# A change to a kernel

A Trainium2 kernel in raw Bass. Each change is traced through the code before it is run; then its result is given, and at the end why.

## The inputs

The reference program's inputs, by name, type and shape:

~~~text
L0_attn_inputs: float32 [1, 2048, 1024]
L0_attn_conv_w: float32 [3, 1024, 768]
L0_attn_conv_b: float32 [768]
L0_attn_wq: float32 [256, 16, 64]
L0_attn_bq: float32 [16, 64]
L0_attn_wk: float32 [256, 16, 64]
L0_attn_bk: float32 [16, 64]
L0_attn_wv: float32 [256, 16, 64]
L0_attn_bv: float32 [16, 64]
L0_attn_wo: float32 [16, 64, 256]
L0_attn_bo: float32 [256]
L0_attn_proj_w: float32 [256, 1024]
L0_attn_proj_b: float32 [1024]
L0_ffn_weight: float32 [1024, 1024]
L0_ffn_bias: float32 [1024]
L0_ffn_gate_w: float32 [8, 1024]
L0_ffn_in_channel_scale: float32 [8, 1024]
L0_ffn_out_channel_scale: float32 [8, 1024]
~~~

## The kernel

This version passes the check below. Parts that the changes do not touch are left out, as marked.

~~~python
from collections import namedtuple
from contextlib import ExitStack
import concourse.bass as bass
from concourse import mybir
F32 = mybir.dt.float32
F32R = mybir.dt.float32r
ALU = mybir.AluOpType
ACT = mybir.ActivationFunctionType
AX = mybir.AxisListType
P = 128
T = 2048
D = 1024
KD = D // P
E = 8
QROWS = 32
W = 256
WC = W // P
NCH = 3 * WC
TAPS = 3
H = 16
DH = 64
HE = H * DH
KH = HE // P
EPS = 1e-5
MASKED = -8e9
SCALE = 0.125
HALF = 512
FTOK = 256
FT = FTOK // P
NG = T // FTOK
PIECES = [[], [0], [1], [2, 3]]
def wait(eng, sem, value):
    if not isinstance(value, int) or value > 0:
        eng.wait_ge(sem, value)
def group_loop(eng, body):
    for g in range(NG):
        body(g, g % 2)
def first_round(g):
    return isinstance(g, int) and g == 0
def early(g):
    return isinstance(g, int) and g < 2
def late(g):
    return isinstance(g, int) and g == NG - 1
def exists(g):
    return not isinstance(g, int) or 0 <= g < NG
def halves(cols):
    middle = (cols.start + cols.stop) // 2
    return slice(cols.start, middle), slice(middle, cols.stop)
SET_UP = ("first_loaded", "gate_loaded", "bias_loaded", "scales_loaded", "rows_zeroed", "adder_scales", "bias_halved", "w_signed",
          "w_loaded0", "w_loaded1", "w_loaded2", "w_loaded3")
# ... lines 51 to 58 left out
def feed_forward(nc, sems, set_up, turn, src, dst, w_t, bias, gate_t, ics, ocs, ident, X, conv, sb, banks):
    tag = f"f{turn + 1}"
    def sem(name):
        return sems.enter_context(nc.semaphore(f"{tag}_{name}"))
# ... lines 63 to 123 left out
    def by_two(g):
        return isinstance(g, int) and g >= NG - 2
    def normed_bank(g, c):
        return p_t if by_two(g) and c % 2 else p_n
    def normed_planes(g, c):
        return normed_bank(g, c)[:].rearrange("p (k s m) -> p k s m", k=4, s=4)
    def plane_part(g, c, planes):
        return Xp[:, c % 2 * 4:c % 2 * 4 + 4, planes, bass.ds(g * (FTOK // 4) + (c // 2 * 32 + 1), 32)]
    def scale_bank(g, k):
        if first_round(g):
            return (p_s[:, 0, :], p_s[:, 1, :], p_n[:], p_t[:])[k % 4]
        return p_s[:, k % 2, :]
    def sync(sp):
        def load_x(g, p):
            if isinstance(g, int) and g in (2, 3):
                sp.wait_ge(t_full, 4 * g - 4)
            sp.dma_start(xin[:, p], srcv[g]).then_inc(x_loaded[p], 16)
        def load_tiles():
            sp.dma_start(xin[:, 0, 0, :], srcv[0][:, 0, :]).then_inc(first_loaded, 16)
            sp.dma_start(xin[:, 0, 1, :], srcv[0][:, 1, :]).then_inc(x_loaded[0], 16)
        def load_gate():
            sp.wait_ge(rows_zeroed, 1 + 2 * turn)
            sp.dma_start(gateT[:, 0:KD * E].rearrange("p (k e) -> p k e", e=E),
                         gate_t.rearrange("(k p) e -> p k e", p=P)).then_inc(gate_loaded, 16)
        def load_scales():
            sp.wait_ge(rows_zeroed, 2 + 2 * turn)
            for q in range(4):
                for rows, scales in zip(scale_rows, (ics, ocs)):
                    sp.dma_start(rows[32 * q:32 * q + E, :], scales).then_inc(scales_loaded, 16)
        def load_w(s):
            sp.dma_start(w_raw[:, 2 * s:2 * s + 2, :], wv[s]).then_inc(w_loaded[s], 16)
        def load_bias():
            sp.dma_start(hbias[:], bias.partition_broadcast(P)).then_inc(bias_loaded, 16)
        def load_res(g, t):
            if first_round(g):
                sp.wait_ge(adder_scales, 9 + 9 * turn)
            sp.dma_start(res[:, t, :], srcv[g][:, t, :]).then_inc(res_loaded[t], 16)
        def store(g, p):
            sp.wait_ge(y_done, 4 * g + 4)
            sp.dma_start(dstv[g], y[:, p]).then_inc(y_stored[p], 16)
# ... lines 164 to 178 left out
        def stored():
            for count in y_stored:
                sp.wait_ge(count, 16 * (NG // 2) + 1)
        return SyncSteps(load_x, load_tiles, load_gate, load_scales, load_w, load_bias, load_res, store, stored, body)
    def pool(pool):
        def zero_gate():
            pool.memset(gateT[:], 0.0).then_inc(rows_zeroed, 1)
        def zero_scales():
            pool.memset(scale_rows[0], 0.0)
            pool.memset(scale_rows[1], 0.0).then_inc(rows_zeroed, 1)
        def set_half():
            pool.memset(minus_half[:], -0.5).then_inc(consts, 1)
        def zero_routing():
            pool.memset(rt4[:], 0.0).then_inc(consts, 1)
            if X is not None:
                pool.memset(Xp[:, :, :, 0:1], 0.0).then_inc(consts, 1)
                pool.memset(Xp[:, :, :, ROW - 1:ROW], 0.0).then_inc(consts, 1)
        def halve_bias():
            pool.wait_ge(bias_loaded, 16 + 16 * turn)
            for half in halves(slice(0, D)):
                for part in halves(half):
                    last = pool.tensor_scalar(hbias[:, part], hbias[:, part], 0.5, None, ALU.mult)
            last.then_inc(bias_halved, 1)
        def power(g):
            if first_round(g):
                pool.wait_ge(consts, 1)
            wait(pool, x_normed, g)
            pool.wait_ge(ln_var, g + 1)
            pool.tensor_tensor(rstd[:], vpe[:], minus_half[:], ALU.pow).then_inc(ln_rstd, 1)
        def differences(g):
            quads = bass.ds(g * (FTOK // 4) + 1, FTOK // 4)
            pool.wait_ge(n_copied, 4 * g + 5)
            for to, of in ((2, 0), (3, 1)):
                for k in (slice(0, KD // 2), slice(KD // 2, KD)):
                    last = pool.tensor_tensor(Xp[:, k, to, quads], Xp[:, k, to, quads], Xp[:, k, of, quads], ALU.subtract)
            last.then_inc(differenced, 1)
        def body(g, p):
# ... lines 216 to 219 left out
            for q in range(4):
                t, h = q // 2, slice(q % 2 * HALF, q % 2 * HALF + HALF)
                pool.wait_ge(res_loaded[t], 16 * g + 16)
                for part in halves(h):
# ... lines 224 to 244 left out
    def vector(dve):
        def start():
            started = y_stored + ([n_full, n_copied, n_rstd, y_normed] if X is not None else [])
            for n, count in enumerate(started):
                dve.memset(start_cells[:, n:n + 1], 0.0).then_inc(count, 1)
        def constants():
            dve.tensor_reduce(four_to_one[:], ident[:].rearrange("p (q r) -> p r q", q=4)[:, 0:E, :], AX.X, ALU.add).then_inc(adder_scales, 1)
            for q in range(4):
                dve.memset(minus_low[32 * q:32 * q + 32, :], -1.0 if q % 2 else 0.0).then_inc(adder_scales, 1)
# ... lines 254 to 266 left out
        def mean_var(g):
            dve.wait_ge(ln_stats, g + 1)
            dve.memset(wait_cell[:], 0.0)
            for t in range(FT):
                last = dve.bn_aggr(mv[:, t, :], st6[:, t])
            last.then_inc(ln_mean, 1)
            dve.wait_ge(ln_mean, g + 1)
            wait(dve, ln_rstd, g)
            dve.tensor_scalar(vpe[:], mv[:, :, 1], EPS, None, ALU.add).then_inc(ln_var, 1)
        def stats(g, p):
            for t in range(FT):
                tile_stats(g, p, t)
            mean_var(g)
        def normalise_tile(g, p, t):
            dve.wait_ge(ln_rstd, g + 1)
            done = dve.tensor_scalar(xin[:, p, t, :], xin[:, p, t, :], mv[:, t, 0:1], rstd[:, t:t + 1], ALU.subtract, ALU.mult)
            if t == FT - 1:
                done.then_inc(x_normed, 1)
        def normalise(g, p):
            for t in range(FT):
                normalise_tile(g, p, t)
        def scale_parts(n):
            rows, high, out = scale_rows[n], rounded[n], (ics3, ocs3)[n]
            dve.wait_ge(consts, 2)
            dve.wait_ge(adder_scales, 5 + 2 * n + 9 * turn)
            dve.wait_ge(scales_loaded, 128 + 128 * turn)
            dve.tensor_copy(high[:], rows).then_inc(adder_scales, 1)
            dve.wait_ge(adder_scales, 6 + 2 * n + 9 * turn)
            dve.scalar_tensor_tensor(out[:], high[:].bitcast(F32), minus_low[:, 0:1], rows, ALU.mult,
                                     ALU.add).then_inc(adder_scales, 1)
        def softmax_begin(g):
            log = p_r[:, 0:FT * E].rearrange("p (t e) -> p t e", t=FT)
            dve.wait_ge(lt_full, g + 1)
            wait(dve, r_full, g)
            dve.tensor_reduce(r_max[:], log, AX.X, ALU.max).then_inc(sm_step, 1)
            dve.wait_ge(sm_step, 6 * g + 1)
            dve.tensor_tensor(r_exp[:], log, r_max[:].unsqueeze(2).broadcast_to([P, FT, E]),
                              ALU.subtract).then_inc(sm_step, 1)
        def softmax_end(g):
# ... lines 306 to 309 left out
            dve.wait_ge(sm_step, 6 * g + 4)
            dve.tensor_tensor(r_exp[:], r_exp[:], r_max[:].unsqueeze(2).broadcast_to([P, FT, E]),
                              ALU.mult).then_inc(sm_step, 1)
            dve.wait_ge(sm_step, 6 * g + 5)
            dve.tensor_copy(r_hi[:], r_exp[:]).then_inc(sm_step, 1)
# ... lines 315 to 320 left out
        def softmax(g):
            softmax_begin(g)
            softmax_end(g)
        def scale(g, p, k):
            bank = scale_bank(g, k)
            dve.wait_ge(s_full, 8 * g + k + 1)
            dve.tensor_tensor(bank[:, FTOK:HALF], xT[p][:, k, :], bank[:, 0:FTOK], ALU.mult).then_inc(scaled, 1)
        def low(g, p, k):
            dve.wait_ge(hi_done, 8 * g + k + 1)
            wait(dve, m_full, 4 * g - 4)
            dve.tensor_tensor(a_lo[p][:, k, :], scale_bank(g, k)[:, FTOK:HALF], a_hi[p][:, k, :].bitcast(F32),
                              ALU.subtract).then_inc(lo_done, 1)
        def out_stats(g, p, t):
            dve.wait_ge(y_done, 4 * g + 2 * t + 2)
            if t == 0:
                wait(dve, y_normed, g + 1)
            for h in range(2):
                last = dve.bn_stats(nst6[:, t, h, :], y[:, p, t, h * HALF:h * HALF + HALF])
            if t == FT - 1:
                last.then_inc(n_stats, 1)
        def out_mean_var(g):
            dve.wait_ge(n_stats, g + 1)
            dve.memset(wait_cell[:], 0.0)
            for t in range(FT):
                last = dve.bn_aggr(nmv[:, t, :], nst6[:, t])
            last.then_inc(n_mean, 1)
            dve.wait_ge(n_mean, g + 1)
            wait(dve, n_rstd, g + 1)
            dve.tensor_scalar(nvpe[:], nmv[:, :, 1], EPS, None, ALU.add).then_inc(n_var, 1)
        def out_normalise(g, p, t):
            dve.wait_ge(n_rstd, g + 2)
            dve.wait_ge(y_stored[p], 8 * (g - p) + 17)
            done = dve.tensor_scalar(y[:, p, t, :], y[:, p, t, :], nmv[:, t, 0:1], nrstd[:, t:t + 1],
                                     ALU.subtract, ALU.mult)
            if t == FT - 1:
                done.then_inc(y_normed, 1)
        def last_stats(t):
            g, p = NG - 1, (NG - 1) % 2
# ... lines 359 to 369 left out
        def last_normalise(t):
            dve.wait_ge(n_rstd, NG + t + 1)
            dve.tensor_scalar(res[:, t, :], y[:, (NG - 1) % 2, t, :], nmv[:, t, 0:1], nrstd[:, t:t + 1],
                              ALU.subtract, ALU.mult).then_inc(y_normed, 1)
        def difference(g, c):
            dve.wait_ge(n_copied, 4 * g + c + 2)
            dve.tensor_tensor(plane_part(g, c, slice(2, 4)), normed_planes(g, c)[:, :, 2:4, :], plane_part(g, c, slice(0, 2)),
                              ALU.subtract).then_inc(n_differenced, 1)
        def body(g, p):
            for q in range(4):
# ... lines 380 to 432 left out
                dve.tensor_tensor(y[:, p, q // 2, q % 2 * HALF:q % 2 * HALF + HALF], p_m[:, q % 2, :],
                                  oscale[:, q % 2, :], ALU.mult).then_inc(m_scaled, 1)
        return VectorSteps(start, constants, tile_stats, mean_var, stats, normalise_tile, normalise, scale_parts,
                           softmax_begin, softmax_end, softmax, scale, low, None if X is None else last_stats, None if X is None else last_normalise,
                           None if X is None else difference, body)
    def scalar(act):
        def copy_t(g, p, q):
            act.wait_ge(t_full, 4 * g + q + 1)
            wait(act, scaled, 8 * g - 16 + 2 * q + 2)
            bank = p_n if early(g) and q % 2 else p_t
            act.copy(xT[p][:, 2 * q:2 * q + 2, :], bank[:].rearrange("p (k t) -> p k t", k=2)).then_inc(t_copied, 1)
        def copy_logits(g):
            act.wait_ge(l_full, g + 1)
            act.copy(logT[:], p_r[:, 0:FTOK]).then_inc(l_copied, 1)
        def exponent(g):
            act.wait_ge(sm_step, 6 * g + 2)
            act.activation(r_exp[:], r_exp[:], ACT.Exp).then_inc(sm_exp, 1)
        def copy_routing(g, p):
            act.wait_ge(r_full, g + 1)
            act.copy(rT[:, p, :], p_r[:, 0:FTOK]).then_inc(r_copied, 1)
        def high(g, p, k):
            act.wait_ge(scaled, 8 * g + k + 1)
            wait(act, m_full, 4 * g - 4)
            act.copy(a_hi[p][:, k, :], scale_bank(g, k)[:, FTOK:HALF]).then_inc(hi_done, 1)
        def sign_w(k):
            act.wait_ge(w_loaded[k // 2], 16 + 16 * turn)
            act.activation(wsign[:, k, :], w_raw[:, k, :], ACT.Sign).then_inc(w_signed, 1)
        def copy_normed(g, c):
            act.wait_ge(n_full, 4 * g + c + 2)
            planes = slice(0, 2) if by_two(g) else slice(0, 4)
            act.copy(plane_part(g, c, planes), normed_planes(g, c)[:, :, planes, :]).then_inc(n_copied, 1)
        def body(g, p):
# ... lines 465 to 493 left out
    def tensor(pe):
# ... lines 495 to 507 left out
        def logits(g, p):
            if first_round(g):
                pe.wait_ge(gate_loaded, 16 + 16 * turn)
            pe.wait_ge(t_copied, 4 * g + 4)
            wait(pe, r_copied, g)
            for k in range(KD):
                rows = slice(QROWS * (k % 4), QROWS * (k % 4) + QROWS)
                last = pe.matmul(p_r[rows, 0:FTOK], gateT[:, k * E:k * E + QROWS], xT[p][:, k, :], start=(k < 4), stop=(k >= KD - 4))
            last.then_inc(l_full, 1)
        def logits_back(g):
            if first_round(g):
                pe.wait_ge(adder_scales, 1 + 9 * turn)
            pe.wait_ge(l_copied, g + 1)
            for t in range(FT):
                last = pe.matmul(p_r[:, t * E:t * E + E], logT[:, t * P:t * P + P], four_to_one[:], start=True, stop=True)
            last.then_inc(lt_full, 1)
        def routing(g):
            pe.wait_ge(routing_ready, g + 1)
            for t in range(FT):
                last = pe.transpose(p_r[:, t * P:t * P + P], rt4[:, t, :], ident[:])
            last.then_inc(r_full, 1)
        def in_scale(g, p, k):
            pe.wait_ge(r_copied, g + 1)
            if first_round(g) and k == 0:
                pe.wait_ge(adder_scales, 7 + 9 * turn)
            if not first_round(g):
                wait(pe, lo_done, 8 * g + k - 1)
            elif k >= 2:
                wait(pe, lo_done, k - 3)
                pe.wait_ge(t_copied, 8)
            pe.matmul(scale_bank(g, k)[:, 0:FTOK], ics3[:, k * P:k * P + P], rT[:, p, :],
                      start=True, stop=True).then_inc(s_full, 1)
        def out_scale(g, p, q):
            wait(pe, o_copied, 4 * g + q)
            if first_round(g) and q == 0:
                pe.wait_ge(adder_scales, 9 + 9 * turn)
            pe.matmul(p_o[:], rT[:, p, q // 2 * P:q // 2 * P + P], ocs3[:, q % 2 * HALF:q % 2 * HALF + HALF],
                      start=True, stop=True).then_inc(o_full, 1)
# ... lines 546 to 612 left out
def first_phase(nc, block, sems, set_up, x, x1, w_t, bias, gate_t, ics, ocs, ident, X, conv, conv_banks):
    with ExitStack() as ctx:
        def sb(name, shape, dt=F32):
            if name == "w_raw":
                return nc.alloc_sbuf_tensor_at("f1_w_raw", shape, dt, offset=conv.at)
            return ctx.enter_context(nc.sbuf_tensor(f"f1_{name}", shape, dt))
        def ps(name, shape):
            return ctx.enter_context(nc.psum_tensor(f"f1_{name}", shape, F32))
# ... lines 621 to 646 left out
        def _(pool):
            f = first.pool(pool)
            f.zero_gate()
            f.zero_scales()
            f.set_half()
            f.zero_routing()
            f.power(0)
            f.power(1)
            f.power(2)
            f.halve_bias()
            group_loop(pool, f.body)
# ... lines 658 to 747 left out
ROW = QUADS4 + 2
KQ = KD // 2
STAGES = 3
RING = 3
PAIRS = STAGES * NCH * 2
ENTRIES = 2 * PAIRS
UNITS_C = STAGES * NCH
EARLY = (NG - 2) * (FTOK // 4)
def by_tile(planes):
    return planes.rearrange("p s (t m) -> p t s m", t=GT)
class Convolution:
    def __init__(self, nc, sems, at, conv_w):
        def sem(name):
            return sems.enter_context(nc.semaphore(f"c_{name}"))
        def sb(name, shape, dt=F32, offset=None):
            size = 4
            for n in shape[1:]:
                size *= n
            if offset is None:
                offset = self.end
                self.end += -(-size // 32) * 32
            return nc.alloc_sbuf_tensor_at(f"c_{name}", shape, dt, offset=offset)
# ... lines 770 to 791 left out
    def first_split_high(self, act, c):
        act.wait_ge(self.chunk_used, 16 * (UNITS_C - 1) + c // KQ * 8 + c % KQ + 1)
        act.wait_ge(self.first_taken, 2 * NCH + c + 1)
        act.wait_ge(self.y_final, c + 1)
        tokens = by_tile(self.Y[:, c, :, 0:GTOK // 4])
        act.copy(self.xs[0][:, c, :].rearrange("p (t s m) -> p t s m", t=GT, s=4), tokens).then_inc(self.xs_hi, 1)
    def first_split_low(self, dve, c):
        high, low = (x[:, c, :].rearrange("p (t s m) -> p t s m", t=GT, s=4) for x in self.xs)
        tokens = by_tile(self.Y[:, c, :, 0:GTOK // 4])
        dve.wait_ge(self.xs_hi, c + 1)
        dve.tensor_tensor(low, tokens, high.bitcast(F32), ALU.subtract).then_inc(self.xs_lo, 1)
    def used(self, i):
        return 8 * (i // 2 + 1) if i < 4 else 4 * (i + 1)
    def half(self, i):
        slot, part = ((0, 0), (1, 0), (0, 1), (1, 1), (2, 0), (2, 1))[i % (2 * RING)]
        return self.ring_f[:, slot, part, :]
    def slot_free(self, i):
        last = 2 * PAIRS // STAGES
        return self.used(last - (4, 3, 1)[i - last] if i < last + RING else i - RING)
    def first_data(self, dve, Xp, ks, cols):
        quads = slice(cols.start + 1, cols.stop + 1)
        for f in range(2):
            dve.scalar_tensor_tensor(self.vf[:, f, ks, cols], Xp[:, ks, 2, quads], -2.0 if f else 2.0, Xp[:, ks, 3, quads],
                                     ALU.mult, ALU.add).then_inc(self.data_ready, ks.stop - ks.start)
    def early_data(self, dve, Xp, pair):
        self.first_data(dve, Xp, slice(2 * pair, 2 * pair + 2), slice(0, EARLY))
    def late_data(self, dve, Xp, half):
        self.first_data(dve, Xp, slice(KQ * half, KQ * half + KQ), slice(EARLY, QUADS4))
    def early_product(self, pe, out, k, f):
        i, q = k // KQ * 2 + f, k % KQ
        pe.wait_ge(self.filter_ready, i + 1)
        pe.wait_ge(self.data_ready, k // 2 * 4 + 2 * f + 2)
        pe.matmul(out, self.half(i)[:, q * P:q * P + P], self.vf[:, f, k, 0:EARLY], start=k == 0, stop=k == KD - 1)
    def load(self, sp, n):
        j, c, h = n // (2 * NCH), n // 2 % NCH, n % 2
        if 2 <= n < 2 * NCH + 2 or n >= 4 * NCH + 2:
            sp.wait_ge(self.filter_ready, 2 * (n - 2) + 2)
        elif n >= 2 * NCH + 2:
            sp.wait_ge(self.sum_made, 2 * (n - 2 - 2 * NCH) + 2)
        taps = slice(0, TAPS, 1 if j < 2 else 2)
        sp.dma_start(self.raw[:, h, taps, :], self.conv_w[c, h, :, taps, :]).then_inc(self.raw_loaded[h], 16)
    def outer_scale(self, act, n):
        h = n % 2
        act.wait_ge(self.raw_loaded[h], 16 * (n // 2) + 16)
        act.mul(self.raw[:, h, 2, :], self.raw[:, h, 2, :], 4.0).then_inc(self.outer_scaled, 1)
    def outer_sum(self, pool, n):
        h = n % 2
        if n < 2 * NCH:
            pool.wait_ge(self.outer_scaled, n + 1)
        else:
            pool.wait_ge(self.raw_loaded[h], 16 * (n // 2) + 16)
        for part in halves(slice(0, KQ * P)):
            last = pool.tensor_tensor(self.raw[:, h, 0, part], self.raw[:, h, 0, part], self.raw[:, h, 2, part], ALU.add)
        last.then_inc(self.outer_made, 1)
    def first_filter(self, dve, n, f):
        i, h = 2 * n + f, n % 2
        dve.wait_ge(self.outer_made, n + 1)
        if i >= 2 * RING:
            dve.wait_ge(self.chunk_used, self.used(i - 2 * RING))
        dve.scalar_tensor_tensor(self.half(i), self.raw[:, h, 1, :], -2.0 if f else 2.0, self.raw[:, h, 0, :],
                                 ALU.mult, ALU.add).then_inc(self.filter_ready, 1)
def conv_phase(nc, block, sems, conv, conv_b, Yd, X, attention_weights, x_room, biases, p_m, first):
    def sem(name):
        return sems.enter_context(nc.semaphore(f"c_{name}"))
# ... lines 856 to 866 left out
    with ExitStack() as ctx:
        p_u = ctx.enter_context(nc.psum_tensor("c_p_u", [P, 4, QUADS4], F32))
# ... lines 869 to 871 left out
        def plane(k, s, first=1):
            return Xp[:, k, s, first:first + QUADS4]
        def refill(r):
            return 4 * (r // 8) + r % 4, r // 4 % 2
# ... lines 876 to 898 left out
        def _(pool):
            def shift(k):
                wait(pool, plane_step, 7 * k - 5)
                for part in halves(slice(0, QUADS4)):
                    last = pool.tensor_tensor(room[:, 0, part], plane(k, 3, 0)[:, part], plane(k, 1, 0)[:, part], ALU.add)
                last.then_inc(shifted, 1)
                wait(pool, plane_step, 7 * k - 3)
                for part in halves(slice(0, QUADS4)):
                    last = pool.tensor_tensor(room[:, 1, part], plane(k, 0, 2)[:, part], plane(k, 0)[:, part], ALU.subtract)
                last.then_inc(shifted, 1)
# ... lines 909 to 918 left out
            def high(n, f):
                i, h = 2 * n + f, n % 2
                if n < 4 * NCH:
                    act.wait_ge(sum_made, i - 4 * NCH + 1)
                    source = p_u[:, 2 * h + f, :]
                else:
                    act.wait_ge(raw_loaded[h], 16 * (n // 2) + 16)
                    source = raw[:, h, 2 * f, :]
                act.wait_ge(chunk_used, conv.slot_free(i))
                act.copy(ring[:, i % RING, 0, :], source).then_inc(filter_high, 1)
            def second_high(k):
                act.wait_ge(plane_step, 7 * k + 7)
                act.copy(vh[:, 0, k, :], plane(k, 0)).then_inc(data_hi, 1)
                act.copy(vh[:, 1, k, :], plane(k, 3)).then_inc(data_hi, 1)
            def third_high(r):
                k, f = refill(r)
                act.wait_ge(chunk_used, 16 * (2 * NCH - 1) + r + 1)
                act.copy(vh[:, f, k, :], plane(k, 1 + f)).then_inc(data_hi, 1)
            def take_second(n):
                act.wait_ge(chunk_used, 16 * n + 16)
                wait(act, first_taken, n)
                act.mul(room[:, 2], p_m[:, n % 2, 1, :], 1.0 / 24).then_inc(second_taken, 1)
# ... lines 941 to 1001 left out
        def _(dve):
            def planes(k):
                done = 7 * k
                p0, p1, r, w = (plane(k, s) for s in range(4))
                dve.wait_ge(data_ready, 16 + 8 * (k // KQ) + 8)
                dve.wait_ge(shifted, 2 * k + 2)
                wait(dve, plane_step, done)
                dve.scalar_tensor_tensor(p_u[:, 0, :], p1, -3.0, w, ALU.mult, ALU.add).then_inc(plane_step, 1)
                dve.scalar_tensor_tensor(p_u[:, 1, :], room[:, 0], 4.0, w, ALU.mult, ALU.add).then_inc(plane_step, 1)
                dve.scalar_tensor_tensor(p0, p0, -3.0, r, ALU.mult, ALU.add).then_inc(plane_step, 1)
                dve.scalar_tensor_tensor(r, r, -5.0, room[:, 1], ALU.mult, ALU.add).then_inc(plane_step, 1)
                dve.wait_ge(plane_step, done + 2)
                dve.scalar_tensor_tensor(p1, p1, -4.0, p_u[:, 1, :], ALU.mult, ALU.add).then_inc(plane_step, 1)
                dve.wait_ge(plane_step, done + 3)
                dve.tensor_tensor(w, p_u[:, 0, :], p0, ALU.subtract).then_inc(plane_step, 1)
                dve.tensor_tensor(p0, p_u[:, 0, :], p0, ALU.add).then_inc(plane_step, 1)
            def sums(n):
                h = n % 2
                dve.wait_ge(outer_made, n + 1)
                if n < 2 * NCH + 2:
                    dve.wait_ge(plane_step, 7 * KD)
                else:
                    dve.wait_ge(filter_ready, 2 * n - 2)
                dve.tensor_tensor(p_u[:, 2 * h, :], raw[:, h, 0, :], raw[:, h, 1, :], ALU.add).then_inc(sum_made, 1)
                dve.tensor_tensor(p_u[:, 2 * h + 1, :], raw[:, h, 0, :], raw[:, h, 1, :], ALU.subtract).then_inc(sum_made, 1)
            def finish(n, f):
                i, h = 2 * n + f, n % 2
                if n < 2 * NCH:
                    conv.first_filter(dve, n, f)
                else:
                    dve.wait_ge(filter_high, i - 4 * NCH + 1)
                    source = p_u[:, 2 * h + f, :] if n < 4 * NCH else raw[:, h, 2 * f, :]
                    dve.tensor_tensor(ring[:, i % RING, 1, :], source, ring[:, i % RING, 0, :].bitcast(F32),
                                      ALU.subtract).then_inc(filter_ready, 1)
            def second_low(r):
                k, f = refill(r)
                dve.wait_ge(data_hi, 2 * k + f + 1)
                dve.wait_ge(chunk_used, 16 * (NCH - 1) + r + 1)
                dve.tensor_tensor(vl[:, f, k, :], plane(k, 3 * f), vh[:, f, k, :].bitcast(F32), ALU.subtract).then_inc(data_ready, 1)
            def third_low(r):
                k, f = refill(r)
                dve.wait_ge(data_hi, 16 + r + 1)
                dve.tensor_tensor(vl[:, f, k, :], plane(k, 1 + f), vh[:, f, k, :].bitcast(F32), ALU.subtract).then_inc(data_ready, 1)
            def add(n):
                j, c = n // NCH, n % NCH
                first, second = p_m[:, n % 2, 0, :], p_m[:, n % 2, 1, :]
                if j == 0:
                    dve.wait_ge(second_taken, n + 1)
                    dve.scalar_tensor_tensor(Y[:, c, 0], first, 1.0 / 24, room[:, 2], ALU.mult, ALU.add)
                    dve.scalar_tensor_tensor(Y[:, c, 3], first, 1.0 / 24, room[:, 2], ALU.mult, ALU.subtract).then_inc(first_taken, 1)
                if j == 1:
                    dve.wait_ge(second_taken, n + 1)
                    dve.scalar_tensor_tensor(second, first, -1.0 / 6, room[:, 1], ALU.mult, ALU.subtract).then_inc(y_added, 1)
                    dve.scalar_tensor_tensor(first, first, -1.0 / 6, room[:, 0], ALU.mult, ALU.add).then_inc(y_added, 1)
                    dve.wait_ge(y_scaled, c + 1)
                    dve.wait_ge(y_added, 5 * c + 1)
# ... lines 1058 to 1062 left out
                if j == 2:
                    dve.wait_ge(chunk_used, 16 * n + 16)
                    dve.wait_ge(y_added, 5 * c + 5)
                    dve.scalar_tensor_tensor(Y[:, c, 0], first, 0.25, Y[:, c, 0], ALU.mult, ALU.add).then_inc(first_taken, 1)
                    dve.tensor_tensor(Y[:, c, 3], second, Y[:, c, 3], ALU.add).then_inc(y_final, 1)
            for n in range(2, 2 * NCH):
# ... lines 1069 to 1072 left out
                if n - 2 < KD:
                    planes(n - 2)
            sums(2 * NCH)
            for r in range(8):
                second_low(r)
            finish(2 * NCH, 0)
            sums(2 * NCH + 1)
            for r in range(8, 12):
                second_low(r)
# ... lines 1082 to 1087 left out
            finish(2 * NCH + 1, 1)
            sums(2 * NCH + 2)
            for n in range(2 * NCH + 2, 4 * NCH):
                if n + 1 < 4 * NCH:
                    sums(n + 1)
                finish(n, 0)
                if n % 2:
# ... lines 1095 to 1119 left out
        def _(pe):
            def bank_taken(n, f):
                if n < 2:
                    return
                if f == 0:
                    pe.wait_ge(first_taken, n - 1)
                elif n - 2 < NCH:
                    pe.wait_ge(second_taken, n - 1)
                elif n - 2 < 2 * NCH:
                    pe.wait_ge(first_taken, n - 1)
                else:
                    pe.wait_ge(y_final, n - 2 - 2 * NCH + 1)
            def product(n, h, f, q):
                j, c = n // NCH, n % NCH
                i, k = 4 * n + 2 * h + f, KQ * h + q
                slot, cols = i % RING, slice(q * P, q * P + P)
                start, stop = h == 0 and q == 0, h == 1 and q == KQ - 1
                if q == 0:
                    pe.wait_ge(filter_ready, i + 1)
                if c == 0:
                    pe.wait_ge(data_ready, 16 * (j + 1) + 8 * h + 4 * f + (q + 1 if j else KQ))
                out = p_m[:, n % 2, f, :]
                if j == 0:
                    quads = slice(0 if c else EARLY, QUADS4)
                    last = pe.matmul(out[:, quads], conv.half(i)[:, cols], vf[:, f, k, quads], start=start, stop=stop)
                else:
                    pe.matmul(out, ring[:, slot, 0, cols], vh[:, f, k, :], start=start, stop=False)
                    pe.matmul(out, ring[:, slot, 0, cols], vl[:, f, k, :], start=False, stop=False)
                    last = pe.matmul(out, ring[:, slot, 1, cols], vh[:, f, k, :], start=False, stop=stop)
                last.then_inc(chunk_used, 1)
            for n in range(UNITS_C):
                for h in range(2):
                    if n == 0:
                        for q in range(KQ):
                            for f in range(2):
                                product(n, h, f, q)
                    else:
                        for f in range(2):
                            if h == 0:
                                bank_taken(n, f)
                            for q in range(KQ):
                                product(n, h, f, q)
GT = 4
GTOK = GT * P
AG = T // GTOK
QUADS = H // 4
UNITS = QUADS * GT
SLOTS = 4
T_LAG, V_LAG = 3, 4
ROUNDS = UNITS + V_LAG
WEIGHTS = ("wq", "wk", "wv", "wo")
def general(first, last):
    rounds = [[] for _ in range(ROUNDS)]
    for u in range(4 * QUADS - 4):
        rounds[u].append(("qk", 0, u + 4 + (0, 1, -1, 0)[u % 4]))
    if first:
        for n in range(GT):
            rounds[n].append(("v", 0, GT + n))
    else:
        for n, u in enumerate((1, 3, 5, 7, 12, 13, 14, 15) if last else (1, 3, 5, 7, 9, 11, 12, 13)):
            rounds[u].append(("proj", -1, n))
    after = [("wo", 0, m) for m in range(WC)]
    if not last:
        for n, part in enumerate((0, 2, 1, 3)):
            rounds[14 + n].append(("qk", 1, part))
        rounds[ROUNDS - 1].append(("v", 1, 0))
        after = [("v", 1, n) for n in range(1, 2 * GT)] + after
    return rounds, after
BEFORE = [("qk", 0, part) for part in range(4)] + [("v", 0, n) for n in range(GT)]
AFTER = [("proj", 0, n) for n in range(2 * GT)]
TAKES_FIRST = (0, 2, 4, 6, 8, 10, 14, 15)
LOW_ROUNDS = (8, 12, 16, 19)
SPLIT_ROUNDS = (9, 10, 11, 12, 14, 15)
def flat(first, last):
    rounds, after = general(first, last)
    return sum(rounds, []) + after
def number(g, first, last, step):
    start = len(BEFORE) if first else len(BEFORE) + len(flat(True, False)) + len(flat(False, False)) * (g - 1)
    return start + flat(first, last).index(step)
SECOND_AT = dict(wsign=0, w_raw=0, xin=4 * 4 * ROW * 4, y=6 * 4 * ROW * 4)
SECOND_FROM_CONV = dict(xT0=0, ics_hi=12288, rt4=16384, ocs_hi=20480, rT=24576, logT=26624, xT1=32768, ocs3=61440, ocs_raw=61440, a_hi0=65536, ics3=73728, ics_raw=73728,
                        a_lo0=77824, res=112640, oscale=120832, hbias=124928, a_hi1=129024, a_lo1=137216)
SECOND_SMALL = 94368
def attention_phase(nc, block, sems, conv, Yd, x1, x2, x_room, x_at, wp, bp, ident, second_phase):
    def sem(name):
        return sems.enter_context(nc.semaphore(f"a_{name}"))
    proj_loaded, mask_made = sem("proj_loaded"), sem("mask_made")
    wp_hi, wp_lo = sem("wp_hi"), sem("wp_lo")
    y_loaded = [sem(f"y_loaded{s}") for s in range(2)]
    xs_hi, xs_lo = conv.xs_hi, conv.xs_lo
    gen_full = sem("gen_full")
    q_ready, k_ready, v_ready = sem("q_ready"), sem("k_ready"), sem("v_ready")
    s_full, s_masked, s_max, s_bias, exp_done = sem("s_full"), sem("s_masked"), sem("s_max"), sem("s_bias"), sem("exp_done")
    sum_inverted, probs_ready = sem("sum_inverted"), sem("probs_ready")
    pt_full, pt_copied, pv_done = sem("pt_full"), sem("pt_copied"), sem("pv_done")
    o_hi, o_lo = sem("o_hi"), sem("o_lo")
    oo_hi, oo_lo = sem("oo_hi"), sem("oo_lo")
    x_loaded, x_biased, x_summed, x_stored = ([sem(f"{n}{t}") for t in range(GT)] for n in ("x_loaded", "x_biased", "x_summed", "x_stored"))
    x1v = x1.rearrange("(g t m s) d -> g t s m d", s=4, m=P // 4, t=GT)
    x2v = x2.rearrange("(g t m s) d -> g t s m d", s=4, m=P // 4, t=GT)
    plane_rows = [slice(32 * s, 32 * s + 32) for s in range(4)]
    with ExitStack() as ctx:
        def sb(name, shape, offset, dt=F32):
            return nc.alloc_sbuf_tensor_at(f"a_{name}", shape, dt, offset=conv.at + offset)
        def ps(name, shape):
            return ctx.enter_context(nc.psum_tensor(f"a_{name}", shape, F32))
        hi, lo = {}, {}
        for n, name in enumerate(WEIGHTS):
            for part, w in enumerate((hi, lo)):
                w[name] = x_room[:, 2 * n + part, 0:WC * HE].rearrange("p (c n) -> p c n", c=KH if name == "wo" else WC)
        xs = conv.xs
        oo = [x[:, 2 * WC:NCH, :] for x in xs]
        q = sb("q", [P, 2, 2, GTOK], 12288)
        kk = sb("kk", [P, 2, 2, GTOK], 20480)
        bps = sb("bps", [P, D], 28672)
        v = sb("v", [P, GT, HE], 45056)
        s = sb("s", [P, SLOTS, 4, P], 65536)
        yc = sb("yc", [P, 2, 4, GTOK // 4], 73728)
        pt = sb("pt", [P, SLOTS, 4, P], 77824)
        residual = sb("residual", [P, 2, D], 86016)
        nmx = sb("nmx", [P, SLOTS, 4], 94208)
        sums = sb("sums", [P, SLOTS, 4], 94272)
        start_cells = sb("start_cells", [P, 2], 94336)
        wp_raw = sb("wp_raw", [P, WC, D], 96256)
        lo["wp"] = sb("wp_lo", [P, WC, D], 96256, F32R)
        hi["wp"] = sb("wp_hi", [P, WC, D], 104448, F32R)
        oT = [sb("oT_hi", [P, KH, GTOK], 112640, F32R), sb("oT_lo", [P, KH, GTOK], 129024, F32R)]
        small = conv.end - conv.at
        bqs, bks, bvs, bos = conv.bqs, conv.bks, conv.bvs, conv.bos
        mask = sb("mask", [P, P], small + 128)
        order = conv.room[:, 2, QUADS4 - P:QUADS4]
# ... lines 1251 to 1253 left out
        def second_sb(name, shape, dt=F32):
            if name in SECOND_AT:
                offset = x_at + SECOND_AT[name]
            elif name in SECOND_FROM_CONV:
                offset = conv.at + SECOND_FROM_CONV[name]
            else:
                offset, size = small_at[0], 4
                for n in shape[1:]:
                    size *= n
                small_at[0] += -(-size // 32) * 32
                assert small_at[0] <= conv.at + 96256
            return nc.alloc_sbuf_tensor_at(f"f2_{name}", shape, dt, offset=offset)
        second = second_phase(second_sb, (p_s[:, 0, :], p_s[:, 1, :], p_t[:, 0, :], p_t[:, 1, :], p_o, p_g))
        Yp = Yd.rearrange("c p (s m) -> c p s m", s=4)
        def tokens(c):
            return by_tile(yc[:, c % 2])
        def place(g, t):
            n, before = (t, 0 if t >= 2 else 2 * g) if isinstance(g, int) and g == AG - 1 else (t % 2, 2 * g + t // 2)
            return n, residual[:, n, :] if n < 2 else v[:, n, :], before
        def parts(tensors):
            (lh, ll), (rh, rl) = tensors
            return ((lh, rh), (lh, rl), (ll, rh))
        def groups(eng, body):
            body(0, True, False)
            with eng.Fori(1, AG - 1) as g:
                body(g, False, False)
            body(AG - 1, False, True)
# ... lines 1281 to 1283 left out
            def load_y(g, c):
                sp.wait_ge(xs_lo, NCH * g + c - 1)
                sp.dma_start(yc[:, c % 2], Yp[c, :, :, bass.ds(g * (GTOK // 4), GTOK // 4)]).then_inc(y_loaded[c % 2], 16)
            def load_x(g, t):
                n, room, before = place(g, t)
                if n < 2:
                    sp.wait_ge(x_stored[n], 64 * before + 1)
                for s, rows in enumerate(plane_rows):
                    sp.dma_start(room[rows, :], x1v[g, t, s]).then_inc(x_loaded[n], 16)
            def store_x(g, t):
                n, room, before = place(g, t)
                sp.wait_ge(x_summed[n], 2 * before + 2)
                for s, rows in enumerate(plane_rows):
                    sp.dma_start(x2v[g, t, s], room[rows, :]).then_inc(x_stored[n], 16)
# ... lines 1298 to 1337 left out
                    store_x(g - 1, 3)
                if last:
                    load_x(g, 1)
            groups(sp, body)
            sp.wait_ge(pv_done, UNITS * AG)
            load_x(AG - 1, 2)
            load_x(AG - 1, 3)
            s2.load_x(2, 0)
            sp.wait_ge(gen_full, number(AG - 1, False, True, ("wo", 0, WC - 1)) + 1)
            s2.load_bias()
            for t in range(FT):
                s2.load_res(0, t)
            s2.load_x(3, 1)
            for t in range(GT):
                store_x(AG - 1, t)
            for t in range(GT):
                n, _, before = place(AG - 1, t)
                sp.wait_ge(x_stored[n], 64 * (before + 1) + (n < 2))
            group_loop(sp, s2.body)
            s2.store(NG - 1, (NG - 1) % 2)
            s2.stored()
        @block.gpsimd
        def _(pool):
            s2 = second.pool(pool)
            pool.wait_ge(conv.first_taken, NCH)
            for a in range(4):
                rows = slice(32 * a, 32 * a + 32)
                wait(pool, mask_made, 3 * a)
                pool.memset(order[:], 0.0).then_inc(mask_made, 1)
                pool.wait_ge(mask_made, 3 * a + 1)
                pool.affine_select(out=order[:].rearrange("p (s m) -> p s m", s=4), in_=order[:].rearrange("p (s m) -> p s m", s=4),
                                   compare_op=ALU.is_ge, fill=MASKED, base=-(P - 1) * a,
                                   pattern=[[-1, 4], [-4, P // 4]], channel_multiplier=4).then_inc(mask_made, 1)
                pool.wait_ge(mask_made, 3 * a + 2)
                pool.tensor_copy(mask[rows, :], order[rows, :]).then_inc(mask_made, 1)
            pool.wait_ge(proj_loaded, 2 * 16)
            def split_low(g, c):
                pool.wait_ge(xs_hi, NCH * g + c + 1)
                high, low = (x[:, c, :].rearrange("p (t s m) -> p t s m", t=GT, s=4) for x in xs)
                for t in (slice(0, GT // 2), slice(GT // 2, GT)):
                    last = pool.tensor_tensor(low[:, t], tokens(c)[:, t], high.bitcast(F32)[:, t], ALU.subtract)
                last.then_inc(xs_lo, 1)
            def add_bias(g, t):
                n, room, before = place(g, t)
                pool.wait_ge(x_loaded[n], 64 * before + 64)
                for half in halves(slice(0, D)):
                    for part in halves(half):
                        last = pool.tensor_tensor(room[:, part], room[:, part], bps[:, part], ALU.add)
                last.then_inc(x_biased[n], 1)
            def body(g, first, last):
                if last:
                    s2.zero_gate()
                    pool.wait_ge(xs_lo, NCH * AG)
                    s2.zero_scales()
                if not first:
                    add_bias(g - 1, 0)
                    add_bias(g - 1, 1)
                for u in range(UNITS):
                    pool.wait_ge(sum_inverted, UNITS * g + u + 1)
                    r = u % SLOTS
                    pool.tensor_tensor(s[:, r], s[:, r], sums[:, r].unsqueeze(2).broadcast_to([P, 4, P]),
                                       ALU.mult).then_inc(probs_ready, 1)
                    for c in range(NCH):
                        if not last and u == SPLIT_ROUNDS[c]:
                            split_low(g + 1, c)
                    if not first and u == 5:
                        add_bias(g - 1, 2)
                    if not first and u == (12 if last else 9):
                        add_bias(g - 1, 3)
                    if last and u == 5:
                        s2.set_half()
                        s2.power(0)
                if last:
                    pool.wait_ge(s_full, UNITS * AG)
                    s2.zero_routing()
            groups(pool, body)
            add_bias(AG - 1, 0)
            add_bias(AG - 1, 1)
            s2.power(1)
            pool.wait_ge(gen_full, number(AG - 1, False, True, ("wo", 0, WC - 1)) + 1)
            add_bias(AG - 1, 2)
            s2.power(2)
            add_bias(AG - 1, 3)
            s2.halve_bias()
            group_loop(pool, s2.body)
        @block.scalar
        def _(act):
            s2 = second.scalar(act)
            def split_high(g, c):
                act.wait_ge(y_loaded[c % 2], 48 * g + 16 * (c // 2) - 32)
                act.copy(xs[0][:, c, :].rearrange("p (t s m) -> p t s m", t=GT, s=4), tokens(c)).then_inc(xs_hi, 1)
            def take(g, count, bank, step):
                what, offset, i = step
                p = p_g[:, bank, :]
                if what == "qk" and i % 2 == 0:
                    act.wait_ge(gen_full, count)
                    wait(act, s_full, UNITS * (g + offset) + 4 * (i // 4) - 4)
                    c = i // 2
                    act.activation(q[:, c // 2 % 2, c % 2, :], p, ACT.Identity, bias=bqs[:, c:c + 1]).then_inc(q_ready, 1)
                if what == "v":
                    act.wait_ge(gen_full, count)
                    wait(act, pv_done, UNITS * (g + offset))
                    act.copy(v[:, i // 2, i % 2 * HALF:i % 2 * HALF + HALF], p).then_inc(v_ready, 1)
                if what == "wo":
                    act.wait_ge(gen_full, count)
                    act.activation(oo[0][:, i, :], p, ACT.Identity, bias=bos[:, i:i + 1]).then_inc(oo_hi, 1)
            for c in range(NCH):
                conv.first_split_high(act, c)
            act.wait_ge(conv.attention_biases, 4 * 16)
            for n, step in enumerate(BEFORE):
                take(0, n + 1, n % 2, step)
            act.wait_ge(proj_loaded, 2 * 16)
            act.wait_ge(conv.y_stored, 16 * NCH)
            act.wait_ge(proj_loaded, 2 * 16)
            act.copy(hi["wp"][:], wp_raw[:]).then_inc(wp_hi, 1)
            def body(g, first, last):
                rounds, after = general(first, last)
                for u in range(ROUNDS):
                    if u in TAKES_FIRST:
                        for step in rounds[u]:
                            n = number(g, first, last, step)
                            take(g, n + 1, flat(first, last).index(step) % 2, step)
                    if u < UNITS:
                        act.wait_ge(s_bias, UNITS * g + u + 1)
                        r = u % SLOTS
                        for h in range(4):
                            done = act.activation(s[:, r, h, :], s[:, r, h, :], ACT.Exp, bias=nmx[:, r, h:h + 1],
                                                  scale=SCALE, accum_out=sums[:, r, h:h + 1])
                        done.then_inc(exp_done, 1)
                    if u not in TAKES_FIRST:
                        for step in rounds[u]:
                            n = number(g, first, last, step)
# ... lines 1470 to 1516 left out
        def _(dve):
# ... lines 1518 to 1545 left out
            def body(g, first, last):
                rounds, after = general(first, last)
                for u in range(ROUNDS):
                    if u < UNITS:
# ... lines 1550 to 1552 left out
                        dve.tensor_tensor(s[:, r], p_s[:, u % 2, :].rearrange("p (h t) -> p h t", h=4),
                                          mask[:].unsqueeze(1).broadcast_to([P, 4, P]), ALU.add).then_inc(s_masked, 1)
                        dve.wait_ge(s_masked, n + 1)
                        dve.tensor_reduce(sums[:, r], s[:, r], AX.X, ALU.max).then_inc(s_max, 1)
                        dve.wait_ge(s_max, n + 1)
                        dve.tensor_scalar(nmx[:, r], sums[:, r], -SCALE, None, ALU.mult).then_inc(s_bias, 1)
                    if 1 <= u <= UNITS:
                        n, r = UNITS * g + u - 1, (u - 1) % SLOTS
                        dve.wait_ge(exp_done, n + 1)
                        dve.reciprocal(sums[:, r], sums[:, r]).then_inc(sum_inverted, 1)
                    for step in rounds[u]:
                        n = number(g, first, last, step)
# ... lines 1565 to 1613 left out
        def _(pe):
            s2 = second.tensor(pe)
            def bank_taken(g, step):
                what, offset, i = step
                g = g + offset
                if what == "qk":
                    wait(pe, k_ready if i % 2 else q_ready, 2 * QUADS * g + i // 2 + 1)
                if what == "v":
                    wait(pe, v_ready, 2 * GT * g + i + 1)
                if what == "wo":
                    wait(pe, oo_lo, WC * g + i + 1)
                if what == "proj":
                    n, _, before = place(g, i // 2)
                    wait(pe, x_summed[n], 2 * before + i % 2 + 1)
            def product(g, bank, step):
                what, offset, i = step
                g = g + offset
                if what == "qk":
                    pe.wait_ge(xs_lo, NCH * g + (i % 2 + 1) * WC)
                    name, c0, out = ("wq", "wk")[i % 2], i % 2 * WC, slice(i // 2 * P, i // 2 * P + P)
                    pairs = [(a[:, c, out], b[:, c0 + c, :]) for c in range(WC) for a, b in parts(((hi[name], lo[name]), xs))]
                if what == "v":
                    pe.wait_ge(xs_lo, NCH * g + NCH)
                    tokens, cols = slice(i // 2 * P, i // 2 * P + P), slice(i % 2 * HALF, i % 2 * HALF + HALF)
                    pairs = [(a[:, 2 * WC + c, tokens], b[:, c, cols]) for c in range(WC) for a, b in parts((xs, (hi["wv"], lo["wv"])))]
                if what == "wo":
                    out = slice(i * P, i * P + P)
                    pairs = [(a[:, c, out], b[:, c, :]) for c in range(KH) for a, b in parts(((hi["wo"], lo["wo"]), oT))]
                if what == "proj":
                    pe.wait_ge(oo_lo, WC * g + WC)
                    tokens, cols = slice(i // 2 * P, i // 2 * P + P), slice(i % 2 * HALF, i % 2 * HALF + HALF)
                    pairs = [(a[:, c, tokens], b[:, c, cols]) for c in range(WC) for a, b in parts((oo, (hi["wp"], lo["wp"])))]
                for n, (a, b) in enumerate(pairs):
# ... lines 1647 to 1650 left out
            def body(g, first, last):
# ... lines 1652 to 1654 left out
                def general_product(step):
                    n = steps.index(step)
                    bank_taken(g, two_before[n])
                    product(g, n % 2, step)
                for u in range(ROUNDS):
                    if u < UNITS and u % 2 == 0:
# ... lines 1661 to 1665 left out
                        for b in range(4):
                            c, tokens = b // 2, slice((t0 + b % 2) * P, (t0 + b % 2) * P + P)
                            for i in range(2):
                                rows = slice(DH * i, DH * i + DH)
                                mm = pe.matmul(p_s[:, i, b * P:b * P + P], q[rows, quad % 2, c, tokens],
                                               kk[rows, quad % 2, c, tokens], start=True, stop=True)
# ... lines 1672 to 1674 left out
                    if T_LAG <= u < UNITS + T_LAG:
                        w = u - T_LAG
                        pe.wait_ge(probs_ready, UNITS * g + w + 1)
                        wait(pe, pt_copied, UNITS * g + w - 1)
                        for h in range(4):
# ... lines 1680 to 1733 left out
def macaron_kernel(nc, x, conv_w, conv_b, wq, bq, wk, bk, wv, bv, wo, bo, wp, bp, w_t, bias, gate_t, ics, ocs, out):
    x1 = nc.dram_tensor("x_after_ffn1", (T, D), F32).ap()
    x2 = nc.dram_tensor("x_after_attention", (T, D), F32).ap()
    conv_out = nc.dram_tensor("conv_out", (NCH, P, T), F32).ap()
    with ExitStack() as sems, ExitStack() as ctx:
        ident = ctx.enter_context(nc.sbuf_tensor("ident", [P, P], F32))
        zeroed = sems.enter_context(nc.semaphore("zeroed"))
        set_up = [sems.enter_context(nc.semaphore(f"f_{name}")) for name in SET_UP]
        with nc.Block() as block:
            @block.gpsimd
            def _(pool):
                pool.memset(ident[:], 0.0).then_inc(zeroed, 1)
                pool.wait_ge(zeroed, 1)
                pool.affine_select(out=ident[:], in_=ident[:], compare_op=ALU.not_equal, fill=1.0, base=0,
                                   pattern=[[-1, P]], channel_multiplier=1)
        x_at = nc.sbuf_base
        with nc.sbuf_tensor("X", [P, KD, 4 * ROW], F32) as X:
            x_room = nc.alloc_sbuf_tensor_at("x_room", [P, KD, 4 * ROW], F32R, offset=x_at)
            conv = Convolution(nc, sems, nc.sbuf_base, conv_w)
            def second_phase(sb, banks):
                return feed_forward(nc, sems, set_up, 1, x2, out, w_t, bias, gate_t, ics, ocs, ident, None, None, sb, banks)
            with nc.Block() as block:
                shared = ExitStack()
                conv_banks = shared.enter_context(nc.psum_tensor("c_p_m", [P, 2, 2, QUADS4], F32))
# ... lines 1758 to 1761 left out
def kernel(**inputs):
# ... lines 1763 to 1767 left out
    def chunked(w, n):
        return w.reshape(n, P, -1).transpose(1, 0, 2).reshape(P, -1)
    def columns(b):
        return b.reshape(-1, P).T
# ... lines 1772 to 1785 left out
    for name, value in laid.items():
        value = _np.ascontiguousarray(value)
        arrays[f"in_{name}_dram"] = value
        args.append(nc.dram_tensor(f"in_{name}_dram", value.shape, _mybir.dt.from_np(value.dtype), kind="ExternalInput").ap())
    args.append(nc.dram_tensor("out_0_dram", (T, D), _mybir.dt.float32, kind="ExternalOutput").ap())
# ... lines 1791 to 1794 left out
~~~

## The check

Each version is built for the chip and then run in the instruction-level simulator with its race detector on. The run must end, and the outputs must be finite and agree with the reference within bounds. A version can fail by a data race, a semaphore race, a deadlock, NaN or inf, wrong values, a read of memory that it has not written, or a refusal by the build. The simulator fills memory that was never written with NaN and refuses most reads of bytes that still belong to an earlier tile.

## Change 1, to the kernel above

~~~diff
--- before.py
+++ after.py
@@ -1187,7 +1187,7 @@
     return rounds, after
 BEFORE = [("qk", 0, part) for part in range(4)] + [("v", 0, n) for n in range(GT)]
 AFTER = [("proj", 0, n) for n in range(2 * GT)]
-TAKES_FIRST = (0, 2, 4, 6, 8, 10, 14, 15)
+TAKES_FIRST = (0, 1, 4, 5, 8, 9, 14, 15)
 LOW_ROUNDS = (8, 12, 16, 19)
 SPLIT_ROUNDS = (9, 10, 11, 12, 14, 15)
 def flat(first, last):
@@ -1395,8 +1395,10 @@
                 for u in range(UNITS):
                     pool.wait_ge(sum_inverted, UNITS * g + u + 1)
                     r = u % SLOTS
-                    pool.tensor_tensor(s[:, r], s[:, r], sums[:, r].unsqueeze(2).broadcast_to([P, 4, P]),
-                                       ALU.mult).then_inc(probs_ready, 1)
+                    for heads in (slice(0, 2), slice(2, 4)):
+                        last = pool.tensor_tensor(s[:, r, heads], s[:, r, heads], sums[:, r, heads].unsqueeze(2).broadcast_to([P, 2, P]),
+                                                  ALU.mult)
+                    last.then_inc(probs_ready, 1)
                     for c in range(NCH):
                         if not last and u == SPLIT_ROUNDS[c]:
                             split_low(g + 1, c)
~~~

### Trace

1. The diff, in order.
   - `TAKES_FIRST` goes from (0,2,4,6,8,10,14,15) to (0,1,4,5,8,9,14,15). This moves ScalarE's `take` calls relative to the exponentials. It touches `q`, `v`, the `p_g` banks, `gen_full`, `q_ready` and `v_ready`.
   - In the attention phase's Pool `body(g, first, last)`, the one multiply of `s[:, r]` by `sums[:, r]` becomes two over `heads` 0:2 and 2:4. The result is kept in a variable `last`, and `last.then_inc(probs_ready, 1)` follows.

2. Which rounds hold ScalarE work? `u + 4 + (0, 1, -1, 0)[u % 4]` gives i = 4,6,5,7,8,10,9,11,12,14,13,15 for u = 0..11. `take` on ScalarE acts on even i: rounds 0,1,4,5,8,9. Rounds 2, 6 and 10 carry odd i, which are no-ops there, except v part 6 in round 2 of group 0.

3. Can a take placed ahead of exponential u wait on that exponential?
   - At u=1, i=6 waits for `s_full` 16g+0.
   - At u=5, i=10 waits for 16g+4. At u=9, i=14 waits for 16g+8. Both counts belong to score pairs of earlier rounds.
   - In a middle group the item two before qk 10 is proj 1 (round 3), and two before qk 14 is proj 3 (round 7). Both rounds are earlier.
   - TensorE's transposes at u need `probs_ready` only for `w = u - T_LAG`.
   
   No printed wait closes a cycle.

4. Does v part 6, now after exponential 2 in group 0, hold up anything that exponential needs? The sequence is qk5, v6, qk7, v7, so its bank is next claimed by v7 in round 3. Exponential 2 needs scores of round 2 only. `split_high` has no wait on `gen_full`, so where it sits matters; its call is in left-out lines. In round 9 the take of i=14 only moves earlier, so a later split stays behind it.

5. Operands of the split multiply: `s[:, r, heads]` is [P,2,P]; `sums[:, r, heads]` is [P,2], unsqueezed to [P,2,1] and broadcast to [P,2,P]. All are fp32 in SBUF, legal on Pool. The two parts write disjoint halves (256 elements each). Each core keeps its own partitions and finishes its part of the first instruction before the second; the Trainium skill's GPSIMD page warns only about reads of partitions another core wrote, and there are none here. One increment per round keeps `probs_ready` at 16 per group.

6. What else is called `last` in this scope? The new assignment is directly in `def body(g, first, last)`, not in a helper such as `split_low` or `add_bias`, which have local scopes of their own. So from the first `heads` iteration of u=0 the boolean parameter is replaced by an instruction object. Later lines still read it as the flag: `if not last and u == SPLIT_ROUNDS[c]`, `12 if last else 9`, `if last and u == 5`, and the closing `if last:`. The printed code uses the object only through `then_inc`; an ordinary Python object is true.

7. Group 0, called as `body(0, True, False)`. The head `if last:` is still false. At u=0 `last` becomes an object. For u=0..4 the multiplies run, giving `probs_ready` 1..5. At u=5 the sixth multiply is issued, then `if last and u == 5` is taken: `s2.set_half()` raises `consts`, and `s2.power(0)` is emitted. `power` has `pool.wait_ge(consts, 1)`, then `wait(pool, x_normed, 0)`, which emits nothing, then `pool.wait_ge(ln_var, 1)`.

8. Who raises that `ln_var`? Only `mean_var` of the second feed-forward, on VectorE, after statistics over `x2` rows. Those rows are stored by `store_x` after projections following group 0's attention. Those need group 0's units 6..15, each through `probs_ready` from Pool. TensorE at w=6 waits for 7 and Pool has issued only 6. The ring is closed: Pool waits for `ln_var`, which waits for `x2`, which waits for Pool.

9. Independently of that, `if not last` is never true, so `split_low(g + 1, c)` is never emitted for c=0..5. `xs_lo` stays at NCH = 6, while group 1's qk product has `pe.wait_ge(xs_lo, NCH * g + (i % 2 + 1) * WC)` = 8 for even i. Also, group 0 ends with `pool.wait_ge(s_full, UNITS * AG)` = 64 with only 16 units scored. Each alone stops the run.

10. Could something be met before the stop? The early `set_half` writes a small f2 buffer laid from `SECOND_SMALL` up to 96256, beside the named attention buffers (`start_cells` from 94336, `wp_raw` from 96256), so neither of these two is hit. No wrong output is reached, because Pool halts in group 0.

11. Weighing: the reordered takes and the split operands hold on the printed lines. The rebound `last` is certain on every schedule, and the wait for `ln_var` at round 5 of group 0 is met first, with the missing `xs_lo` increments behind it. The forecast is a deadlock.

Verdict before the run: it deadlocks (chance of passing: 2 in 100).

### Result

The version deadlocked.

~~~text
DeadlockException: Deadlock detected!
simulate(): machine quiescent with 25 timeline(s) still parked — deadlock:
  core 0 I-5311: parked on SemWait { wait: SyncWait { sync_type: semaphore, id: 126, ant_name: Some("c_xs_lo"), wait_mode: sem_ge_imm, wait_value: Some(7), wait_reg: None }, receive_overhead_ns: 0 }
  core 0 I-5725: parked on SemWait { wait: SyncWait { sync_type: semaphore, id: 228, ant_name: Some("f2_ln_var"), wait_mode: sem_ge_imm, wait_value: Some(1), wait_reg: None }, receive_overhead_ns: 35 }
  core 0 I-6361: parked on SemWait { wait: SyncWait { sync_type: semaphore, id: 196, ant_name: Some("a_s_bias"), wait_mode: sem_ge_imm, wait_value: Some(11), wait_reg: None }, receive_overhead_ns: 8 }
[cut]
~~~

## Trying a fix

Steps 6 to 8 found this fault: the rebound flag `last` emits `power(0)` in group 0, hence `f2_ln_var` parked at 1. The `c_xs_lo` wait for 7 is `load_y(1, 2)`, 6 + 2 - 1, starved as in step 9. The message is cut. The instruction needs its own name.

~~~diff
--- before.py
+++ after.py
@@ -1397,7 +1397,7 @@
                     r = u % SLOTS
                     for heads in (slice(0, 2), slice(2, 4)):
-                        last = pool.tensor_tensor(s[:, r, heads], s[:, r, heads], sums[:, r, heads].unsqueeze(2).broadcast_to([P, 2, P]),
-                                                  ALU.mult)
-                    last.then_inc(probs_ready, 1)
+                        scaled_heads = pool.tensor_tensor(s[:, r, heads], s[:, r, heads],
+                                                          sums[:, r, heads].unsqueeze(2).broadcast_to([P, 2, P]), ALU.mult)
+                    scaled_heads.then_inc(probs_ready, 1)
                     for c in range(NCH):
                         if not last and u == SPLIT_ROUNDS[c]:
~~~

With `last` left as the boolean, `split_low` is emitted again in the groups before the final one, and the second feed-forward's set-up stays in the final group. The halves still give one `probs_ready` increment per round. What remains is the moved takes: a left-out line may depend on their place, and only the second half carries the increment, which the race detector could refuse. The printed kernel does the same with its halved operations, so a pass is likely. Chance of passing: 85 in 100.

The patched version passed the check.

The pass confirms that the rebound name was the fault. The patch cures it and gives up neither the reordered takes nor the halved multiply. It adds no wait, and no other printed place needs mending. That the `c_xs_lo` wait for 7 "is `load_y(1, 2)`" is only likely, since that call is in left-out lines and the pass does not settle it. The patched version was not run on a chip.

## Why change 1 failed

The rule is Python scoping: an assignment in a function body rebinds a parameter of the same name for every later line of that call. Before the change, Pool's `body` chained `.then_inc(probs_ready, 1)` directly and bound no instruction, while its helpers kept their own `last` in their own scopes. The emitted program has a real wait cycle, so a chip would hang too (not run).

The trace in hindsight. The forecast of a deadlock was right, and steps 6 to 8 decided it. Step 9's further faults, the missing `split_low` calls and the early `s_full` wait, are absent from the patched version, because `last` is a boolean again there. Its pass settles steps 3 to 5 in the simulator. Step 4 left the place of the `split_high` call open, and step 10 leaned on the left-out start of `small_at`. Step 6 took the truth of the instruction object from ordinary Python, which the emitted wait bears out.

To carry over. When an edit inside a kernel-building function adds a variable for an instruction result, check that its name is not a parameter or flag that later lines of the same scope still test, and list which waits and calls those tests would emit or drop.
